# A change to a kernel

A Trainium2 kernel in raw Bass. Each change is traced through the code before it is run; then its result is given, and at the end why.

## The inputs

From the reference program:

~~~python
kernel_name = 'mk_sandwich_d1_jaxref_r8_aa481d'
_drawn_inputs = setup_inputs
def setup_inputs(seed: int=0):
    np.random.seed(seed)
    _w = jnp.asarray
    def _L0_attn_setup():
        import jax, jax.numpy as jnp
        import numpy as np
        B, N, C = (2, 256, 128)
        H = 16
        D = C // H
        key = jax.random.key(seed)
        ks = jax.random.split(key, 5)
        s = 0.02
        return {'x': jax.random.normal(ks[0], (B, N, C), dtype=jnp.float32), 'qkv_w': jax.random.normal(ks[1], (C, 3 * C), dtype=jnp.float32) * s, 'qkv_b': jax.random.normal(ks[2], (3 * C,), dtype=jnp.float32) * s, 'proj_w': jax.random.normal(ks[3], (C, C), dtype=jnp.float32) * s, 'proj_b': jax.random.normal(ks[4], (C,), dtype=jnp.float32) * s}
    _L0_attn_in = _L0_attn_setup()
    def _L0_ffn_setup():
        import jax, jax.numpy as jnp
        import numpy as np
        D_IN, D_HID = (128, 512)
        def _ternary(key, shape):
            return jax.random.randint(key, shape, -1, 2).astype(jnp.float32)
        def _tlin(x, w, s):
            return jnp.einsum('bsi,oi->bso', x, w) * s
        key = jax.random.key(seed)
        ks = jax.random.split(key, 12)
        inv = lambda fan: 1.0 / np.sqrt(fan).astype(np.float32)
        return {'x': jax.random.normal(ks[0], (4, 256, D_IN), dtype=jnp.float32), 'w1_w': _ternary(ks[1], (D_HID, D_IN)), 'w1_s': jax.random.uniform(ks[2], (D_HID,), dtype=jnp.float32) * inv(D_IN), 'w2_w': _ternary(ks[3], (D_HID, D_IN)), 'w2_s': jax.random.uniform(ks[4], (D_HID,), dtype=jnp.float32) * inv(D_IN), 'h1_w': _ternary(ks[5], (D_HID, D_HID)), 'h1_s': jax.random.uniform(ks[6], (D_HID,), dtype=jnp.float32) * inv(D_HID), 'h2_w': _ternary(ks[7], (D_HID, D_HID)), 'h2_s': jax.random.uniform(ks[8], (D_HID,), dtype=jnp.float32) * inv(D_HID), 'w3_w': _ternary(ks[9], (D_IN, D_HID)), 'w3_s': jax.random.uniform(ks[10], (D_IN,), dtype=jnp.float32) * inv(D_HID)}
    _L0_ffn_in = _L0_ffn_setup()
    _d = {'L0_attn_x': _L0_attn_in['x'], 'L0_attn_qkv_w': _L0_attn_in['qkv_w'], 'L0_attn_qkv_b': _L0_attn_in['qkv_b'], 'L0_attn_proj_w': _L0_attn_in['proj_w'], 'L0_attn_proj_b': _L0_attn_in['proj_b'], 'L0_ffn_w1_w': _L0_ffn_in['w1_w'], 'L0_ffn_w1_s': _L0_ffn_in['w1_s'], 'L0_ffn_w2_w': _L0_ffn_in['w2_w'], 'L0_ffn_w2_s': _L0_ffn_in['w2_s'], 'L0_ffn_h1_w': _L0_ffn_in['h1_w'], 'L0_ffn_h1_s': _L0_ffn_in['h1_s'], 'L0_ffn_h2_w': _L0_ffn_in['h2_w'], 'L0_ffn_h2_s': _L0_ffn_in['h2_s'], 'L0_ffn_w3_w': _L0_ffn_in['w3_w'], 'L0_ffn_w3_s': _L0_ffn_in['w3_s']}
    _x0 = _d['L0_attn_x']
    _d['L0_attn_x'] = jax.random.normal(jax.random.fold_in(jax.random.key(seed), 1), (16, 512, 128), dtype=_x0.dtype)
    del _x0
    return _d
def setup_inputs(seed=0):
    import zlib
    import numpy as np
    out = dict(_drawn_inputs(seed))
    spreads = {}
    factors = {}
    for name, (base, spread) in spreads.items():
        noise = np.random.default_rng([zlib.crc32(name.encode()), seed]).standard_normal(out[name].shape)
        drawn = base * np.exp(spread * noise) if base else spread * noise
        out[name] = jnp.asarray(drawn.astype(out[name].dtype))
    for name, factor in factors.items():
        out[name] = (out[name] * factor).astype(out[name].dtype)
    return out
~~~

## The kernel

This version passes the check below. Parts that the changes do not touch are left out, as marked.

~~~python
import concourse.bass as bass
from concourse import mybir
from contextlib import ExitStack
F32 = mybir.dt.float32
F32R = mybir.dt.float32r
ALU = mybir.AluOpType
ACT = mybir.ActivationFunctionType
AX = mybir.AxisListType
B, N, C, H = 16, 512, 128, 16
D = C // H
P = 128
NT = N // P
G = H // 4
HID = 512
HC = HID // P
QROWS = 3 * 4 * D
MROWS = 8
QUARTERS = 4 * G
LEAD = 6
SCALE = float(D) ** -0.5
EPS = 1e-5
LN_IN, LN_POST, LN_MID, LN_OUT = range(4)
FILLS = (
    [("w3", -3, "act", 1), ("w3T", -3, "dve", 1), ("h2_0", -2, "act", 0), ("xT", 1, "act", 1), ("q", 1, "act", 1),
     ("max1", 0, "act", 1), ("h2_1", -2, "act", 0), ("proj", -1, "act", 1), ("projT", -1, "dve", 1), ("h2_2", -2, "act", 0),
     ("h2_3", -2, "act", 0), ("k", 1, "act", 0), ("v", 1, "dve", 1), ("max2", 0, "act", 1), ("x2T", -1, "act", 0)]
    + [(f"{n}{o}", -1, e, bank) for o in range(HC) for n, e, bank in (("gate", "act", 1), ("up", "dve", 0))]
    + [("max3", 0, "act", 1), ("h1_0", -1, "act", 0), ("h1_1", -1, "act", 0), ("max0", 1, "act", 1),
       ("h1_2", -1, "act", 0), ("h1_3", -1, "act", 0)]
)
H2_STEPS = [(0, 4, 4), (1, 8, 4), (2, 12, 8), (3, 20, 4)]
H1_STEPS = [(0, 44, 4), (1, 48, 4), (2, 52, 8), (3, 60, 4)]
MAX_TURNED = {11: 1, 29: 2, 43: 3, 59: 4}
ORDER = [f[0] for f in FILLS]
STEADY = 4
def sT_bank(u):
    return u % 3 if u < 53 else 0 if u == 53 else (u - 1) % 3
def valid(j):
    return not isinstance(j, int) or 0 <= j < B
def fills_before(b, engine=None):
    if isinstance(b, int):
        return sum(valid(c + off) for c in range(-1, b) for _, off, e, _ in FILLS if engine in (None, e))
    each = sum(engine in (None, e) for _, _, e, _ in FILLS)
    return b * each + (fills_before(STEADY, engine) - STEADY * each)
def fill_count(b, name, engine=None):
    upto = FILLS[:ORDER.index(name) + 1]
    return fills_before(b, engine) + sum(valid(b + off) for _, off, e, _ in upto if engine in (None, e))
def bank_of(name):
    return FILLS[ORDER.index(name)][3]
def fill_engine(name):
    return FILLS[ORDER.index(name)][2]
def bank_user_before(b, name):
    at = ORDER.index(name)
    for n, off, _, _ in reversed(FILLS[:at]):
        if bank_of(n) == bank_of(name) and valid(b + off):
            return b, n
    if isinstance(b, int) and b <= -1:
        return None
    for n, off, _, _ in reversed(FILLS):
        if bank_of(n) == bank_of(name) and valid(b - 1 + off):
            return b - 1, n
    return None
def wait(eng, sem, value):
    if not isinstance(value, int) or value > 0:
        eng.wait_ge(sem, value)
def build(nc, x, qkv_w, qkv_b, proj_w, proj_b, w1_w, w1_s, w2_w, w2_s, h1_w, h1_s, h2_w, h2_s, w3_w, w3_s, out):
    ctx = ExitStack()
    with ctx:
        def sb(name, shape, dt=F32):
            return ctx.enter_context(nc.sbuf_tensor(name, shape, dt))
        def sem(name):
            return ctx.enter_context(nc.semaphore(name))
# ... lines 73 to 86 left out
        h2T = sb("h2T", [P, 2, HC, HID], F32R)
        w3T = sb("w3T", [P, 2, 1, HID], F32R)
        qkvp = sb("qkvp", [P, 2, 4 * C], F32R)
        qk_bias = sb("qk_bias", [P, 2])
# ... lines 91 to 102 left out
        y_out = sb("y_out", [P, NT, C])
        turned = sb("turned", [P, N])
        xT = sb("xT", [P, 2, N], F32R)
        x2T = xT
        q_split = sb("q_split", [P, 3, N], F32R)
        k_split = sb("k_split", [P, 3, N], F32R)
        v_tok = sb("v_tok", [P, NT, C])
        maxes = sb("maxes", [P, 2, NT, 4])
        max_split = sb("max_split", [P, 2, NT, MROWS])
# ... lines 112 to 116 left out
        proj_out = o_chan[:, 1, :]
        ffn_out = turned
        stats = [sb(f"stats{n}", [P, NT, 6]) for n in range(4)]
        mean_var = [sb(f"mean_var{n}", [P, NT, 2]) for n in range(4)]
        rstd = [sb(f"rstd{n}", [P, NT]) for n in range(4)]
        minus_half = sb("minus_half", [P, NT])
        sT_ps = ctx.enter_context(nc.psum_tensor("sT_ps", [P, 3, N], F32))
        s_ps = ctx.enter_context(nc.psum_tensor("s_ps", [P, 2, N], F32))
        o_ps = ctx.enter_context(nc.psum_tensor("o_ps", [P, N], F32))
        fill_ps = ctx.enter_context(nc.psum_tensor("fill_ps", [P, 2, N], F32))
# ... lines 127 to 143 left out
        pv_done = sem("pv_done")
        fill_done = sem("fill_done")
        exp_done = sem("exp_done")
        emptied = {"act": sem("emptied_act"), "dve": sem("emptied_dve")}
        tanh_done = sem("tanh_done")
        gelu_done = sem("gelu_done")
# ... lines 150 to 163 left out
        xT_split = sem("xT_split")
        x2_hi_done = sem("x2_hi_done")
        x2T_split = sem("x2T_split")
        q_hi_done = sem("q_hi_done")
        q_split_done = sem("q_split_done")
        k_hi_done = sem("k_hi_done")
        k_split_done = sem("k_split_done")
        v_placed = sem("v_placed")
        x_mid_done = sem("x_mid_done")
        x_mid_kept = sem("x_mid_kept")
# ... lines 174 to 182 left out
        def turned_weights():
            yield [pre[:, 0, P * o:P * o + P] for o in range(HC)], w1T, 0
            yield [pre[:, 1, P * o:P * o + P] for o in range(HC)], w2T, 0
            yield [pre[:, 2, P * k:P * k + P] for k in range(HC)], w3T, 0
            for src, dst in ((gated, h1T), (acts, h2T)):
                for k in range(HC):
                    yield [src[:, o, P * k:P * k + P] for o in range(HC)], dst, k
        TURNED = 3 + 2 * HC
        WEIGHT_STEP = 46
        block = ctx.enter_context(nc.Block())
        counted = {eng.engine: [eng.alloc_register(f"counted{n}") for n in range(1 + G)]
                   for eng in (nc.sync, nc.vector, nc.gpsimd)}
        def wait_apart(eng, *counts):
            ready = []
            for n, (q, v) in enumerate(counts):
                if not isinstance(v, int):
                    eng.reg_mov(counted[eng.engine][n], v)
                    v = counted[eng.engine][n]
                ready.append((q, v))
            eng.wait_ge(consts_pool, 6)
            for q, v in ready:
                wait(eng, q, v)
        def iterations(eng, body):
            for b in range(-1, STEADY):
                body(b)
            with eng.Fori(STEADY, B - 2) as b:
                body(b)
            for b in range(B - 2, B + 3):
                body(b)
        def score_tile(b, t):
            s = t + LEAD
            j = b + s // QUARTERS
            return j, s % QUARTERS // 4, s % 4
        @block.sync
        def _(sp):
# ... lines 218 to 236 left out
            def move_kq(j, g):
                if not valid(j):
                    return
                wait_apart(sp, (k_split_done, j + 1), (sT_done, (j - 1) * 64 + 16 * g + 16))
                sp.dma_start(q_rows[0:QROWS, g, :].bitcast(F32), q_split[32 * g:32 * g + 32].bitcast(F32)).then_inc(kq_moved[g], 16)
                for i in range(4):
                    h = 4 * g + i
                    sp.dma_start(k_rows[24 * i:24 * i + 24, h, :].bitcast(F32), k_split[D * h:D * h + D].bitcast(F32)).then_inc(kq_moved[g], 16)
            def move_o(j, g):
                if not valid(j):
                    return
                wait_apart(sp, (o_emptied, 4 * j + g + 1), (o_scaled, j),
                           *([(emptied["act"], fill_count(j, "x2T", "act"))] if valid(j - 1) else []))
                for i in range(4):
                    h = 4 * g + i
                    sp.dma_start(o_chan[D * h:D * h + D], o_group[32 * i:32 * i + 2 * D, :]).then_inc(o_moved, 16)
            def body(b):
                move_kq(b, 3)
                move_o(b - 1, 3)
                if valid(b + 2) and (not isinstance(b, int) or b + 2 >= 1):
                    wait_apart(sp, (emptied["act"], fill_count(b, "xT", "act")))
                    sp.dma_start(x_in[:], xr[b + 2]).then_inc(x_in_loaded, 16)
                if valid(b):
# ... lines 260 to 272 left out
        def _(pe):
# ... lines 274 to 277 left out
            def turn_weights(n, blocks):
                if n == 0:
                    pe.wait_ge(rows_loaded, 16 * 5)
                    for task in ("max3", "k"):
                        wait(pe, emptied["act"], fill_count(0, task, "act"))
                if n >= 2:
                    pe.wait_ge(w_lo, n)
                for c, src in enumerate(blocks):
                    last = nc.tensor.transpose(fill_ps[:, n % 2, P * c:P * c + P], src, ident[:])
                last.then_inc(wT_turned, 1)
            def begin(b, name):
                before = bank_user_before(b, name)
                if before:
                    e = fill_engine(before[1])
                    wait(pe, emptied[e], fill_count(*before, e))
                return fill_ps[:, bank_of(name), :]
            def split_product(bank, pairs, part=(0, 1)):
                terms = [(w, xs, u, v) for w, xs in pairs for u, v in ((0, 0), (1, 0), (0, 1))]
                n = len(terms)
                for a in range(part[0] * n // part[1], (part[0] + 1) * n // part[1]):
                    w, xs, u, v = terms[a]
                    last = nc.tensor.matmul(bank, w(u), xs(v), start=(a == 0), stop=(a == n - 1))
                return last
            def hidden(b, layer, w, src, plan, u):
                o, start, steps = next(c for c in plan if c[1] <= u < c[1] + c[2])
                name = f"{layer}_{o}"
                bank = begin(b, name) if u == start else fill_ps[:, bank_of(name), :]
                last = split_product(bank, [(lambda u, k=k: w[:, u, k, P * o:P * o + P], lambda v, k=k: src[:, v, k, :])
                                            for k in range(HC)], (u - start, steps))
                if u == start + steps - 1:
                    last.then_inc(fill_done, 1)
            def turn(b, name, src):
                bank = begin(b, name)
                for k in range(NT):
                    last = nc.tensor.transpose(bank[:, P * k:P * k + P], src(k), ident[:])
                last.then_inc(fill_done, 1)
            def fill(b, u):
                if isinstance(b, int) and b == 0 and WEIGHT_STEP <= u < WEIGHT_STEP + TURNED:
                    turn_weights(u - WEIGHT_STEP, list(turned_weights())[u - WEIGHT_STEP][0])
                if isinstance(b, int) and b == 0 and u == 59:
                    pe.wait_ge(w_lo, TURNED + 1)
                if u == 6 and valid(b - 3):
                    wait(pe, emptied["act"], fill_count(b, "w3", "act"))
                    turn(b, "w3T", lambda k: ffn_out[:, P * k:P * k + P])
                if u == 8 and valid(b + 1):
                    wait(pe, normed[LN_IN], 4 * (b + 2))
                    turn(b, "xT", lambda k: x_in[:, k, :])
                if u in (10, 24) and valid(b + 1):
                    wait(pe, xT_split, b + 2)
                    a = u // 24
                    split_product(begin(b, "qk"[a]), [(lambda u: qkvp[:, u, C * a:C * a + C], lambda v: xT[:, v, :])]).then_inc(fill_done, 1)
                if u in MAX_TURNED:
                    g = MAX_TURNED[u]
                    if valid(b + g // 4):
                        wait(pe, max_split_done, 4 * b + g + 1)
                        bank = begin(b, f"max{g % 4}")
                        for k in range(NT):
                            last = nc.tensor.transpose(bank[0:MROWS, P * k:P * k + P], max_split[:, g % 2, k, :], ident[:])
                        last.then_inc(fill_done, 1)
                if u == 16 and valid(b - 1):
                    wait(pe, oT_split, b)
                    split_product(begin(b, "proj"), [(lambda u: qkvp[:, u, 3 * C:4 * C], lambda v: oT[:, v, :])]).then_inc(fill_done, 1)
                if u == 18 and valid(b - 1):
                    wait(pe, emptied["act"], fill_count(b, "proj", "act"))
                    turn(b, "projT", lambda k: proj_out[:, P * k:P * k + P])
                if 4 <= u < 24 and valid(b - 2):
                    if u < 8:
                        wait(pe, *((hid_lo_dve, 3 * (b - 2) + u - 2) if u < 6 else (hid_lo_pool, 5 * (b - 2) + u - 2)))
                    hidden(b, "h2", h2T, hid_a, H2_STEPS, u)
                if 24 <= u < 28 and valid(b + 1):
                    k = u - 24
                    bank = begin(b, "v") if k == 0 else fill_ps[:, bank_of("v"), :]
                    last = split_product(bank[:, P * k:P * k + P],
                                         [(lambda u: xT[:, u, P * k:P * k + P], lambda v: qkvp[:, v, 2 * C:3 * C])])
                    if k == NT - 1:
                        last.then_inc(fill_done, 1)
                if u == 32 and valid(b - 1):
                    wait(pe, normed[LN_MID], 4 * b)
                    turn(b, "x2T", lambda k: mid_norm[:, k, :])
                if 35 <= u < 43 and valid(b - 1):
                    o = (u - 35) // 2
                    wait(pe, x2T_split, b)
                    name, w = (("up", w2T), ("gate", w1T))[u % 2]
                    split_product(begin(b, f"{name}{o}"), [(lambda u: w[:, u, 0, P * o:P * o + P], lambda v: x2T[:, v, :])]).then_inc(fill_done, 1)
                if u >= 44 and valid(b - 1):
                    if u < 47:
                        wait(pe, hid_lo_pool, 5 * (b - 1) + u - 43)
                    if u == 47:
                        wait(pe, hid_lo_dve, 3 * (b - 1) + 1)
                    hidden(b, "h1", h1T, hid_a, H1_STEPS, u)
                if u < 4 and valid(b - 3):
                    if u == 0:
                        wait(pe, last_lo_done, 2 * (b - 2))
                        begin(b, "w3")
                    last = split_product(fill_ps[:, bank_of("w3"), :], [(lambda u, k=k: w3T[:, u, 0, P * k:P * k + P],
                                                                         lambda v, k=k: hid_b[:, v, k, :]) for k in range(HC)],
                                         (u, 4))
                    if u == 3:
                        last.then_inc(fill_done, 1)
            def transposed_scores(b, t, i):
                g, kt, h, n = t // 4, t % 4, t // 4 * 4 + i, 64 * b + 4 * t + i
                if kt == 0 and i == 0:
                    at = (b - 1, "max0") if g == 0 else (b, f"max{g}")
                    wait(pe, emptied["act"], fill_count(*at, "act"))
                u = 4 * t + i
                wait(pe, exp_done, n + 1 - {53: 2, 54: 4, 55: 2, 56: 4}.get(u, 3))
                nc.tensor.matmul(sT_ps[:, sT_bank(u), :], k_rows[0:QROWS + MROWS, h, P * kt:P * kt + P],
                                 q_rows[0:QROWS + MROWS, g, :], start=True, stop=True).then_inc(sT_done, 1)
            def scores(b, t, i):
                j, g, qt = score_tile(b, t)
                if not valid(j):
                    return
                if qt == 0 and i == 0:
                    wait(pe, kq_moved[g], 80 * (j + 1))
                wait(pe, max_done, 64 * j + 16 * g + 4 * qt + i - 1)
                nc.tensor.matmul(s_ps[:, i % 2, :], q_rows[0:QROWS, g, P * qt:P * qt + P],
                                 k_rows[0:QROWS, 4 * g + i, :], start=True, stop=True).then_inc(s_done, 1)
            def outputs(j, t):
                if not valid(j):
                    return
                g, kt = t // 4, t % 4
                if kt == 0:
                    wait(pe, o_emptied, 4 * j + g)
                    wait(pe, v_placed, 4 * j + g + 1)
                wait(pe, exp_done, 64 * j + 4 * t + 4)
                for i in range(4):
                    last = nc.tensor.matmul(o_ps[32 * i:32 * i + 2 * D, :], v_cols[:, kt, 4 * g + i, :], probs[:, t % 2, i, :],
                                            start=(kt == 0), stop=(kt == 3))
                last.then_inc(pv_done, 1)
            def body(b):
                for t in range(QUARTERS):
                    for i in range(4):
                        if valid(b):
                            transposed_scores(b, t, i)
                        scores(b, t, i)
                        fill(b, 4 * t + i)
                    outputs(b - 1 if t == 0 else b, (t - 1) % QUARTERS)
            iterations(pe, body)
        @block.scalar
        def _(act):
            act.wait_ge(small_loaded, 16 * 8)
            def empty(b, name, dst, src=None, rows=P, **kw):
                act.wait_ge(fill_done, fill_count(b, name))
                src = fill_ps[0:rows, bank_of(name), :]
                nc.scalar.activation(dst, src, ACT.Identity, **kw).then_inc(emptied["act"], 1)
            def gelu(last):
                act.wait_ge(emptied["act"], last)
                for half in (slice(0, 2), slice(2, 4)):
                    nc.scalar.activation(acts[:, half, :], pre[:, half, :], ACT.Gelu).then_inc(gelu_done, 1)
            def empty_h2(b, o):
                empty(b, f"h2_{o}", pre[:, o, :], scale=sh2[:, o:o + 1])
            def empty_maxima(b, g):
                empty(b, f"max{g}", q_rows[QROWS:QROWS + MROWS, g, :], rows=MROWS)
            def other(b, u):
                if u == 0 and valid(b - 2):
                    if valid(b - 3):
                        wait(act, last_lo_done, 2 * (b - 2))
                    gelu(fill_count(b - 1, "h1_3", "act"))
                if u == 3 and valid(b - 3):
                    wait(act, x2T_split, min(b - 1, B) if isinstance(b, int) else b - 1)
                    empty(b, "w3", ffn_out[:], scale=s3[:, 0:1])
                if u == 7 and valid(b - 2):
                    empty_h2(b, 0)
                if u == 8 and valid(b + 1):
                    wait(act, x2T_split, b - 1)
                    empty(b, "xT", turned[:])
                if u == 10 and valid(b + 1):
                    wait(act, xT_split, b + 2)
                    empty(b, "q", turned[:], bias=qk_bias[:, 0:1])
                if u in MAX_TURNED:
                    g = MAX_TURNED[u]
                    if valid(b + g // 4):
                        empty_maxima(b, g % 4)
                if u == 16 and valid(b - 1):
                    empty(b, "proj", proj_out[:], bias=proj_bias[:, 0:1])
                if u in (11, 19, 23) and valid(b - 2):
                    empty_h2(b, {11: 1, 19: 2, 23: 3}[u])
                if u == 20 and valid(b - 2):
                    wait(act, x_mid_done, b - 1)
                    wait(act, out_added, b - 2)
                    nc.scalar.activation(x_kept[:], x_mid[:], ACT.Identity).then_inc(x_mid_kept, 1)
                if u == 24 and valid(b - 2):
                    gelu(fill_count(b, "h2_3", "act"))
                if u == 25 and valid(b + 1):
                    wait(act, q_split_done, b + 2)
                    empty(b, "k", turned[:], bias=qk_bias[:, 1:2])
                if u == 32 and valid(b - 1):
                    wait(act, k_split_done, min(b + 2, B) if isinstance(b, int) else b + 2)
                    empty(b, "x2T", turned[:])
                if u in (35, 37, 39, 41) and valid(b - 1):
                    o = (u - 35) // 2
                    empty(b, f"gate{o}", pre[:, o, :], scale=s1[:, o:o + 1])
                if u in (37, 39, 41, 43) and valid(b - 1):
                    o = (u - 37) // 2
                    act.wait_ge(emptied["act"], fill_count(b, f"gate{o}", "act"))
                    act.wait_ge(emptied["dve"], fill_count(b, f"up{o}", "dve"))
                    nc.scalar.activation(pre[:, o, :], pre[:, o, :], ACT.Tanh, scale=0.5).then_inc(tanh_done, 1)
                if u in (44, 45, 46, 48) and valid(b - 2):
                    k = min(u - 44, 3)
                    if k % 2 == 0:
                        wait(act, gelu_done, 4 * (b - 2) + 3 + k // 2)
                    nc.scalar.activation(hid_b[:, 0, k, :], acts[:, k, :], ACT.Identity).then_inc(last_hi_done, 1)
                if u in (47, 51, 59, 63) and valid(b - 1):
                    o = (47, 51, 59, 63).index(u)
                    empty(b, f"h1_{o}", pre[:, o, :], scale=sh1[:, o:o + 1])
            def body(b):
                for t in range(QUARTERS):
                    for i in range(4):
                        u = 4 * t + i
                        if valid(b):
                            if i == 0:
                                wait(act, pv_done, 16 * b + t - 1)
                            act.wait_ge(sT_done, 64 * b + u + 1)
                            nc.scalar.activation(probs[:, t % 2, i, :], sT_ps[:, sT_bank(u), :], ACT.Exp,
                                                 scale=SCALE).then_inc(exp_done, 1)
                        other(b, u)
            iterations(act, body)
        @block.vector
        def _(dve):
            nc.vector.memset(k_rows[:, 0:H // 2, :].bitcast(F32), 0.0).then_inc(zeros_dve, 1)
            nc.vector.memset(o_ps[:], 0.0).then_inc(zeros_dve, 1)
            dve.wait_ge(qkvp_loaded, 16 * 2)
            nc.vector.tensor_copy(qkvp[:, 0, :], pre[:, 3, :]).then_inc(w_hi, 1)
            dve.wait_ge(w_hi, 1)
            nc.vector.tensor_tensor(qkvp[:, 1, :], pre[:, 3, :], qkvp[:, 0, :].bitcast(F32), ALU.subtract).then_inc(w_lo, 1)
            def split_weights(n, dst, k):
                dve.wait_ge(wT_turned, n + 1)
                nc.vector.tensor_copy(dst[:, 0, k, :], fill_ps[:, n % 2, :]).then_inc(w_hi, 1)
                dve.wait_ge(w_hi, n + 2)
                nc.vector.tensor_tensor(dst[:, 1, k, :], fill_ps[:, n % 2, :], dst[:, 0, k, :].bitcast(F32), ALU.subtract).then_inc(w_lo, 1)
            def take_stats(ln, src, tiles=range(NT)):
                for k in tiles:
                    nc.vector.bn_stats(stats[ln][:, k, :], src[:, k, :]).then_inc(stats_done[ln], 1)
            def aggregate(ln, j):
                wait_apart(dve, (stats_done[ln], 4 * (j + 1)))
                for k in range(NT):
                    nc.vector.bn_aggr(mean_var[ln][:, k, :], stats[ln][:, k, :]).then_inc(mean_done[ln], 1)
            def normalise(ln, j, dst, src, tiles=range(NT)):
                dve.wait_ge(rstd_done[ln], j + 1)
                for k in tiles:
                    nc.vector.tensor_scalar(dst[:, k, :], src[:, k, :], mean_var[ln][:, k, 0:1], rstd[ln][:, k:k + 1],
                                            ALU.subtract, ALU.mult).then_inc(normed[ln], 1)
            def tokens(a):
                return a[:].rearrange("p (k c) -> p k c", c=C)
            def twice(a):
                return a[:].rearrange("p (a n) -> p a n", a=1).broadcast_to([P, 2, N])
            def empty_o(j, g):
                if not valid(j):
                    return
                dve.wait_ge(pv_done, 16 * j + 4 * g + 4)
                wait(dve, o_moved, 64 * (4 * j + g))
                nc.vector.tensor_copy(o_group[:], o_ps[:]).then_inc(o_emptied, 1)
            def split_hi(dst, src, part):
                nc.vector.tensor_copy(dst[:, 0, part, :], src[:, part, :]).then_inc(hid_hi_done, 1)
            def split_lo(dst, src, part):
                nc.vector.tensor_tensor(dst[:, 1, part, :], src[:, part, :], dst[:, 0, part, :].bitcast(F32), ALU.subtract).then_inc(hid_lo_dve, 1)
            def other(b, u):
                if isinstance(b, int) and b == 0 and WEIGHT_STEP <= u < WEIGHT_STEP + TURNED:
# ... lines 536 to 546 left out
                if u == 7 and valid(b - 3):
                    dve.wait_ge(fill_done, fill_count(b, "w3T"))
                    wait(dve, out_stored, 16 * (b - 3))
                    nc.vector.tensor_copy(y_out[:], tokens_of_bank("w3T")).then_inc(emptied["dve"], 1)
                if u == 4:
                    empty_o(b - 1, 3)
                if u in (20, 37, 52):
                    empty_o(b, (u - 20) // 16)
                if u in (12, 13) and valid(b - 3):
                    dve.wait_ge(emptied["dve"], fill_count(b, "w3T", "dve"))
                    take_stats(LN_OUT, y_out, range(2 * u - 24, 2 * u - 22))
                if u == 9 and valid(b + 1):
                    wait_apart(dve, (emptied["act"], fill_count(b, "xT", "act")))
                    nc.vector.tensor_copy(xT[:, 0, :], turned[:]).then_inc(x_hi_done, 1)
                if u == 13 and valid(b - 3):
                    aggregate(LN_OUT, b - 3)
                if 8 <= u < 12 and valid(b - 1):
                    dve.wait_ge(o_moved, 256 * b)
                    part = slice(P * (u - 8), P * (u - 7))
                    nc.vector.reciprocal(o_chan[:, 1, part], o_chan[:, 1, part]).then_inc(sums_inverted, 1)
                if u == 12 and valid(b - 1):
                    dve.wait_ge(sums_inverted, 4 * b)
                    nc.vector.tensor_tensor(o_chan[:, 0, :], o_chan[:, 0, :], o_chan[:, 1, :], ALU.mult).then_inc(o_scaled, 1)
                    wait_apart(dve, (o_scaled, b), (oT_split, b - 1))
                    nc.vector.tensor_copy(oT[:, 0, :], o_chan[:, 0, :]).then_inc(o_hi_done, 1)
                if u == 14 and valid(b + 1):
                    wait_apart(dve, (emptied["act"], fill_count(b, "q", "act")),
                               *((kq_moved[g], 80 * (b + 1)) for g in range(G)))
                    nc.vector.tensor_copy(q_split[:, 0:2, :], twice(turned)).then_inc(q_hi_done, 1)
                if u in (16, 17) and valid(b - 3):
                    normalise(LN_OUT, b - 3, y_out, y_out, range(2 * u - 32, 2 * u - 30))
                if u == 19 and valid(b - 1):
                    dve.wait_ge(fill_done, fill_count(b, "projT"))
                    nc.vector.tensor_copy(y_post[:], tokens_of_bank("projT")).then_inc(emptied["dve"], 1)
                    dve.wait_ge(emptied["dve"], fill_count(b, "projT", "dve"))
                    take_stats(LN_POST, y_post)
                if u == 20 and valid(b - 1):
                    aggregate(LN_POST, b - 1)
                if u in (22, 23) and valid(b - 1):
                    normalise(LN_POST, b - 1, y_post, y_post, range(2 * u - 44, 2 * u - 42))
                if u in (26, 27) and valid(b - 1):
                    dve.wait_ge(x_mid_done, b)
                    take_stats(LN_MID, x_mid, range(2 * u - 52, 2 * u - 50))
                if u == 28:
                    if valid(b - 1):
                        aggregate(LN_MID, b - 1)
                    if valid(b + 1):
                        dve.wait_ge(fill_done, fill_count(b, "v"))
                        wait(dve, v_placed, 4 * (b + 1))
                        nc.vector.tensor_copy(v_tok[:], tokens_of_bank("v")).then_inc(emptied["dve"], 1)
                if u == 29 and valid(b + 1):
                    wait_apart(dve, (emptied["act"], fill_count(b, "k", "act")))
                    nc.vector.tensor_copy(k_split[:, 0:3:2, :], twice(turned)).then_inc(k_hi_done, 1)
                if u in (30, 31) and valid(b - 1):
                    normalise(LN_MID, b - 1, mid_norm, x_mid, range(2 * u - 60, 2 * u - 58))
                if u == 33 and valid(b - 1):
                    wait_apart(dve, (emptied["act"], fill_count(b, "x2T", "act")))
                    nc.vector.tensor_copy(x2T[:, 0, :], turned[:]).then_inc(x2_hi_done, 1)
                if valid(b - 1) and 36 <= u <= 42 and u % 2 == 0:
                    o = (u - 36) // 2
                    dve.wait_ge(fill_done, fill_count(b, f"up{o}"))
                    dve.wait_ge(emptied["act"], fill_count(b, f"gate{o}", "act"))
                    nc.vector.scalar_tensor_tensor(out=gated[:, o, :], in0=fill_ps[:, bank_of(f"up{o}"), :], scalar=s2_half[:, o:o + 1],
                                                   in1=pre[:, o, :], op0=ALU.mult, op1=ALU.mult).then_inc(emptied["dve"], 1)
                if valid(b - 1) and 38 <= u <= 44 and u % 2 == 0:
                    o = (u - 38) // 2
                    wait(dve, tanh_done, 4 * (b - 1) + o + 1)
                    wait(dve, emptied["dve"], fill_count(b, f"up{o}", "dve"))
                    nc.vector.scalar_tensor_tensor(out=gated[:, o, :], in0=pre[:, o, :], scalar=1.0, in1=gated[:, o, :], op0=ALU.add,
                                                   op1=ALU.mult).then_inc(silu_done, 1)
                if valid(b - 1) and 39 <= u <= 45 and u % 2:
                    o = (u - 39) // 2
                    wait_apart(dve, (silu_done, 4 * (b - 1) + o + 1))
                    split_hi(hid_a, gated, slice(o, o + 1))
                    if o == HC - 1:
                        dve.wait_ge(hid_hi_done, 6 * (b - 1) + 4)
                        split_lo(hid_a, gated, slice(o, o + 1))
                if u in (48, 49) and valid(b + 2):
                    dve.wait_ge(x_in_loaded, 16 * (b + 3))
                    take_stats(LN_IN, x_in, range(2 * u - 96, 2 * u - 94))
                if u == 50 and valid(b + 2):
                    aggregate(LN_IN, b + 2)
                if u in (54, 56) and valid(b + 2):
                    normalise(LN_IN, b + 2, x_in, x_in, range(u - 54, u - 52))
            def tokens_of_bank(name):
                return fill_ps[:, bank_of(name), :].rearrange("p (k c) -> p k c", c=C)
            def maximum(b, t, i):
                j, g, qt = score_tile(b, t)
# ... lines 635 to 637 left out
                dve.wait_ge(s_done, n + 1)
                nc.vector.reduce_max(maxes[:, g % 2, qt, i:i + 1], s_ps[:, i % 2, :], AX.X).then_inc(max_done, 1)
                if (qt, i) == (3, 3):
                    hi = max_split[:, g % 2, :, 0:4].bitcast(F32R)
                    dve.wait_ge(max_done, n + 1)
                    nc.vector.tensor_scalar(hi, maxes[:, g % 2, :, :], -1.0, None, ALU.mult).then_inc(max_hi_done, 1)
                    dve.wait_ge(max_hi_done, 4 * j + g + 1)
                    nc.vector.scalar_tensor_tensor(out=max_split[:, g % 2, :, 4:8].bitcast(F32R), in0=maxes[:, g % 2, :, :], scalar=-1.0,
                                                   in1=max_split[:, g % 2, :, 0:4], op0=ALU.mult, op1=ALU.subtract).then_inc(max_split_done, 1)
            def body(b):
                for t in range(QUARTERS):
                    for i in range(4):
                        maximum(b, t, i)
                        other(b, 4 * t + i)
            dve.wait_ge(small_loaded, 16 * 8)
            nc.vector.tensor_scalar(s2_half[:], s2[:], 0.5, None, ALU.mult).then_inc(halved, 1)
            dve.wait_ge(halved, 1)
            dve.wait_ge(x_in_loaded, 16)
# ... lines 656 to 660 left out
        def _(pool):
# ... lines 662 to 665 left out
            pool_ops.memset(v_cols[:, :, :, 1:2 * D:2], 1.0).then_inc(consts_pool, 1)
            pool.wait_ge(consts_pool, 1)
            pool_ops.affine_select(out=ident[:], in_=ident[:], compare_op=ALU.not_equal, fill=1.0, base=0,
                                   pattern=[[-1, P]], channel_multiplier=1).then_inc(consts_pool, 1)
            pool_ops.memset(k_rows[:, H // 2:H, :].bitcast(F32), 0.0).then_inc(consts_pool, 1)
            pool.wait_ge(small_loaded, 16 * 8)
            def inverse_deviation(ln, j):
                wait_apart(pool, (mean_done[ln], 4 * (j + 1)))
                pool_ops.tensor_scalar(rstd[ln][:], mean_var[ln][:, :, 1], EPS, None, ALU.add).then_inc(eps_added[ln], 1)
                pool.wait_ge(eps_added[ln], j + 1)
                pool_ops.tensor_tensor(rstd[ln][:], rstd[ln][:], minus_half[:], ALU.pow).then_inc(rstd_done[ln], 1)
            def split(j, dst, src, hi_done, split_done):
                pool.wait_ge(hi_done, j + 1)
                pool_ops.tensor_tensor(dst[:, 1, :], src, dst[:, 0, :].bitcast(F32), ALU.subtract).then_inc(split_done, 1)
            def split_hidden(dst, src, part):
                return pool_ops.tensor_tensor(dst[:, 1, part, :], src[:, part, :], dst[:, 0, part, :].bitcast(F32), ALU.subtract)
            def place_v(j, g):
                if not valid(j):
                    return
                pool.wait_ge(emptied["dve"], fill_count(j - 1, "v", "dve"))
                wait(pool, pv_done, 16 * (j - 1) + 4 * g + 4)
                for kt in range(NT):
                    src = v_tok[:, kt, 32 * g:32 * g + 32].rearrange("p (h d) -> p h d", d=D)
                    bias = v_bias[:, 32 * g:32 * g + 32].rearrange("p (h d) -> p h d", d=D)
                    last = pool_ops.tensor_tensor(v_cols[:, kt, 4 * g:4 * g + 4, 0:2 * D:2], src, bias, ALU.add)
                last.then_inc(v_placed, 1)
            def body(b):
                if valid(b - 2):
                    pool.wait_ge(hid_hi_done, 6 * (b - 2) + 6)
                    for k in (2, 3):
                        split_hidden(hid_a, acts, slice(k, k + 1)).then_inc(hid_lo_pool, 1)
                place_v(b, 3)
                if valid(b + 1):
                    split(b + 1, xT, turned[:], x_hi_done, xT_split)
                if valid(b - 1):
                    split(b - 1, oT, o_chan[:, 0, :], o_hi_done, oT_split)
                if valid(b - 3):
                    inverse_deviation(LN_OUT, b - 3)
                if valid(b + 1):
                    pool.wait_ge(q_hi_done, b + 2)
                    pool_ops.tensor_tensor(q_split[:, 2, :], turned[:], q_split[:, 0, :].bitcast(F32), ALU.subtract).then_inc(q_split_done, 1)
                if valid(b - 3):
                    pool.wait_ge(normed[LN_OUT], 4 * (b - 2))
                    pool_ops.tensor_tensor(y_out[:], y_out[:], x_kept[:], ALU.add).then_inc(out_added, 1)
                if valid(b - 1):
                    inverse_deviation(LN_POST, b - 1)
                    pool.wait_ge(normed[LN_POST], 4 * b)
                    pool.wait_ge(x_res_loaded, 16 * b)
                    wait(pool, x_mid_kept, b - 1)
                    pool_ops.tensor_tensor(x_mid[:], y_post[:], x_res[:], ALU.add).then_inc(x_mid_done, 1)
                    inverse_deviation(LN_MID, b - 1)
                if valid(b + 1):
                    pool.wait_ge(k_hi_done, b + 2)
                    pool_ops.tensor_tensor(k_split[:, 1, :], turned[:], k_split[:, 0, :].bitcast(F32), ALU.subtract).then_inc(k_split_done, 1)
                if valid(b - 1):
                    split(b - 1, x2T, turned[:], x2_hi_done, x2T_split)
                place_v(b + 1, 0)
                if valid(b - 1):
                    for o in range(HC - 1):
                        pool.wait_ge(hid_hi_done, 6 * (b - 1) + o + 1)
                        split_hidden(hid_a, gated, slice(o, o + 1)).then_inc(hid_lo_pool, 1)
                place_v(b + 1, 1)
                if valid(b - 2):
                    for half in (0, 1):
                        pool.wait_ge(last_hi_done, 4 * (b - 2) + 2 * half + 2)
                        split_hidden(hid_b, acts, slice(2 * half, 2 * half + 2)).then_inc(last_lo_done, 1)
                if valid(b + 2):
                    inverse_deviation(LN_IN, b + 2)
                place_v(b + 1, 2)
            inverse_deviation(LN_IN, 0)
            iterations(pool, body)
INPUTS = ["L0_attn_x", "L0_attn_qkv_w", "L0_attn_qkv_b", "L0_attn_proj_w", "L0_attn_proj_b", "L0_ffn_w1_w", "L0_ffn_w1_s",
          "L0_ffn_w2_w", "L0_ffn_w2_s", "L0_ffn_h1_w", "L0_ffn_h1_s", "L0_ffn_h2_w", "L0_ffn_h2_s", "L0_ffn_w3_w", "L0_ffn_w3_s"]
def kernel(**inputs):
    import numpy as np
    import concourse.bacc as bacc
    from concourse.bass_utils import run_bass_kernel_spmd
    nc = bacc.Bacc("TRN2", target_bir_lowering=False, num_devices=1)
    arrays, args = {}, []
    for name in INPUTS:
        a = np.ascontiguousarray(inputs[name])
        arrays[f"in_{name}"] = a
        args.append(nc.dram_tensor(f"in_{name}", a.shape, mybir.dt.from_np(a.dtype), kind="ExternalInput").ap())
    args.append(nc.dram_tensor("out_x", (B, N, C), F32, kind="ExternalOutput").ap())
# ... lines 750 to 753 left out
~~~

## The check

Each version is built for the chip and then run in the instruction-level simulator with its race detector on. The run must end, and the outputs must be finite and agree with the reference within bounds. A version can fail by a data race, a semaphore race, a deadlock, NaN or inf, wrong values, a read of memory that it has not written, or a refusal by the build. The simulator fills memory that was never written with NaN and refuses most reads of bytes that still belong to an earlier tile.

## Change 1, to the kernel above

~~~diff
--- before.py
+++ after.py
@@ -21,16 +21,16 @@
 EPS = 1e-5
 LN_IN, LN_POST, LN_MID, LN_OUT = range(4)
 FILLS = (
-    [("w3", -3, "act", 1), ("w3T", -3, "dve", 1), ("h2_0", -2, "act", 0), ("xT", 1, "act", 1), ("q", 1, "act", 1),
-     ("max1", 0, "act", 1), ("h2_1", -2, "act", 0), ("proj", -1, "act", 1), ("projT", -1, "dve", 1), ("h2_2", -2, "act", 0),
-     ("h2_3", -2, "act", 0), ("k", 1, "act", 0), ("v", 1, "dve", 1), ("max2", 0, "act", 1), ("x2T", -1, "act", 0)]
+    [("w3", -3, "act", 1), ("w3T", -3, "dve", 1), ("h2_0", -2, "act", 0), ("xT", 1, "act", 1), ("max1", 0, "act", 1),
+     ("h2_1", -2, "act", 0), ("q", 1, "act", 1), ("proj", -1, "act", 1), ("projT", -1, "dve", 1), ("h2_2", -2, "act", 0),
+     ("k", 1, "act", 1), ("max2", 0, "act", 1), ("h2_3", -2, "act", 0), ("v", 1, "dve", 1), ("x2T", -1, "act", 0)]
     + [(f"{n}{o}", -1, e, bank) for o in range(HC) for n, e, bank in (("gate", "act", 1), ("up", "dve", 0))]
     + [("max3", 0, "act", 1), ("h1_0", -1, "act", 0), ("h1_1", -1, "act", 0), ("max0", 1, "act", 1),
        ("h1_2", -1, "act", 0), ("h1_3", -1, "act", 0)]
 )
-H2_STEPS = [(0, 4, 4), (1, 8, 4), (2, 12, 8), (3, 20, 4)]
+H2_STEPS = [(0, 4, 4), (1, 8, 4), (2, 12, 8), (3, 20, 8)]
 H1_STEPS = [(0, 44, 4), (1, 48, 4), (2, 52, 8), (3, 60, 4)]
-MAX_TURNED = {11: 1, 29: 2, 43: 3, 59: 4}
+MAX_TURNED = {11: 1, 27: 2, 43: 3, 59: 4}
 ORDER = [f[0] for f in FILLS]
 STEADY = 4
 def sT_bank(u):
@@ -322,7 +322,7 @@
                 if u == 8 and valid(b + 1):
                     wait(pe, normed[LN_IN], 4 * (b + 2))
                     turn(b, "xT", lambda k: x_in[:, k, :])
-                if u in (10, 24) and valid(b + 1):
+                if u in (12, 24) and valid(b + 1):
                     wait(pe, xT_split, b + 2)
                     a = u // 24
                     split_product(begin(b, "qk"[a]), [(lambda u: qkvp[:, u, C * a:C * a + C], lambda v: xT[:, v, :])]).then_inc(fill_done, 1)
@@ -340,12 +340,12 @@
                 if u == 18 and valid(b - 1):
                     wait(pe, emptied["act"], fill_count(b, "proj", "act"))
                     turn(b, "projT", lambda k: proj_out[:, P * k:P * k + P])
-                if 4 <= u < 24 and valid(b - 2):
+                if 4 <= u < 28 and valid(b - 2):
                     if u < 8:
                         wait(pe, *((hid_lo_dve, 3 * (b - 2) + u - 2) if u < 6 else (hid_lo_pool, 5 * (b - 2) + u - 2)))
                     hidden(b, "h2", h2T, hid_a, H2_STEPS, u)
-                if 24 <= u < 28 and valid(b + 1):
-                    k = u - 24
+                if 28 <= u < 32 and valid(b + 1):
+                    k = u - 28
                     bank = begin(b, "v") if k == 0 else fill_ps[:, bank_of("v"), :]
                     last = split_product(bank[:, P * k:P * k + P],
                                          [(lambda u: xT[:, u, P * k:P * k + P], lambda v: qkvp[:, v, 2 * C:3 * C])])
@@ -441,7 +441,7 @@
                 if u == 8 and valid(b + 1):
                     wait(act, x2T_split, b - 1)
                     empty(b, "xT", turned[:])
-                if u == 10 and valid(b + 1):
+                if u == 12 and valid(b + 1):
                     wait(act, xT_split, b + 2)
                     empty(b, "q", turned[:], bias=qk_bias[:, 0:1])
                 if u in MAX_TURNED:
@@ -450,15 +450,15 @@
                         empty_maxima(b, g % 4)
                 if u == 16 and valid(b - 1):
                     empty(b, "proj", proj_out[:], bias=proj_bias[:, 0:1])
-                if u in (11, 19, 23) and valid(b - 2):
-                    empty_h2(b, {11: 1, 19: 2, 23: 3}[u])
+                if u in (11, 19, 27) and valid(b - 2):
+                    empty_h2(b, {11: 1, 19: 2, 27: 3}[u])
                 if u == 20 and valid(b - 2):
                     wait(act, x_mid_done, b - 1)
                     wait(act, out_added, b - 2)
                     nc.scalar.activation(x_kept[:], x_mid[:], ACT.Identity).then_inc(x_mid_kept, 1)
-                if u == 24 and valid(b - 2):
+                if u == 28 and valid(b - 2):
                     gelu(fill_count(b, "h2_3", "act"))
-                if u == 25 and valid(b + 1):
+                if u == 24 and valid(b + 1):
                     wait(act, q_split_done, b + 2)
                     empty(b, "k", turned[:], bias=qk_bias[:, 1:2])
                 if u == 32 and valid(b - 1):
@@ -569,7 +569,7 @@
                     nc.vector.tensor_tensor(o_chan[:, 0, :], o_chan[:, 0, :], o_chan[:, 1, :], ALU.mult).then_inc(o_scaled, 1)
                     wait_apart(dve, (o_scaled, b), (oT_split, b - 1))
                     nc.vector.tensor_copy(oT[:, 0, :], o_chan[:, 0, :]).then_inc(o_hi_done, 1)
-                if u == 14 and valid(b + 1):
+                if u == 15 and valid(b + 1):
                     wait_apart(dve, (emptied["act"], fill_count(b, "q", "act")),
                                *((kq_moved[g], 80 * (b + 1)) for g in range(G)))
                     nc.vector.tensor_copy(q_split[:, 0:2, :], twice(turned)).then_inc(q_hi_done, 1)
@@ -590,18 +590,18 @@
                 if u == 28:
                     if valid(b - 1):
                         aggregate(LN_MID, b - 1)
-                    if valid(b + 1):
-                        dve.wait_ge(fill_done, fill_count(b, "v"))
-                        wait(dve, v_placed, 4 * (b + 1))
-                        nc.vector.tensor_copy(v_tok[:], tokens_of_bank("v")).then_inc(emptied["dve"], 1)
-                if u == 29 and valid(b + 1):
+                if u == 33 and valid(b + 1):
+                    dve.wait_ge(fill_done, fill_count(b, "v"))
+                    wait(dve, v_placed, 4 * (b + 1))
+                    nc.vector.tensor_copy(v_tok[:], tokens_of_bank("v")).then_inc(emptied["dve"], 1)
+                if u == 25 and valid(b + 1):
                     wait_apart(dve, (emptied["act"], fill_count(b, "k", "act")))
                     nc.vector.tensor_copy(k_split[:, 0:3:2, :], twice(turned)).then_inc(k_hi_done, 1)
                 if u in (30, 31) and valid(b - 1):
                     normalise(LN_MID, b - 1, mid_norm, x_mid, range(2 * u - 60, 2 * u - 58))
-                if u == 33 and valid(b - 1):
-                    wait_apart(dve, (emptied["act"], fill_count(b, "x2T", "act")))
-                    nc.vector.tensor_copy(x2T[:, 0, :], turned[:]).then_inc(x2_hi_done, 1)
+                if u == 32 and valid(b - 1):
+                    wait_apart(dve, (fill_done, fill_count(b, "x2T")))
+                    nc.vector.tensor_copy(x2T[:, 0, :], fill_ps[:, bank_of("x2T"), :]).then_inc(x2_hi_done, 1)
                 if valid(b - 1) and 36 <= u <= 42 and u % 2 == 0:
                     o = (u - 36) // 2
                     dve.wait_ge(fill_done, fill_count(b, f"up{o}"))
@@ -713,11 +713,13 @@
                     pool.wait_ge(x_res_loaded, 16 * b)
                     wait(pool, x_mid_kept, b - 1)
                     pool_ops.tensor_tensor(x_mid[:], y_post[:], x_res[:], ALU.add).then_inc(x_mid_done, 1)
-                    inverse_deviation(LN_MID, b - 1)
                 if valid(b + 1):
                     pool.wait_ge(k_hi_done, b + 2)
                     pool_ops.tensor_tensor(k_split[:, 1, :], turned[:], k_split[:, 0, :].bitcast(F32), ALU.subtract).then_inc(k_split_done, 1)
                 if valid(b - 1):
+                    inverse_deviation(LN_MID, b - 1)
+                if valid(b - 1):
+                    pool.wait_ge(emptied["act"], fill_count(b, "x2T", "act"))
                     split(b - 1, x2T, turned[:], x2_hi_done, x2T_split)
                 place_v(b + 1, 0)
                 if valid(b - 1):
~~~

### Trace

1. The hunks, in order.
- FILLS is reordered, and "k" moves from bank 0 to bank 1. This changes every `fill_count`, `bank_user_before`, `fill_done` and `emptied` count.
- h2_3 now spans u=20..27 in bank 0; max2 moves from u=29 to u=27.
- PE: q at 12, h2 range to 27, v at 28..31.
- ACT: q emptied at 12, k at 24, h2_3 at 27, Gelu of h2 at 28 (`pre`, `acts`, `gelu_done`).
- DVE: q_split at 15, k_split at 25, `v_tok` copy at 33. The x2T high copy moves to 32, reads `fill_ps` bank 0 and waits on `fill_done`.
- Pool: LN_MID rstd moves after the k split; a new wait on `emptied["act"]` precedes the x2T split.

2. Does PE increment `fill_done` in FILLS order? w3 ends at u=3, w3T at 6, h2_0 at 7, xT at 8. At u=11 the `MAX_TURNED` block precedes the h2 block, so max1 comes before h2_1. Then q 12, proj 16, projT 18, h2_2 19, k 24, max2 27, h2_3 27 (max block first again), v 31, x2T 32. This matches the list. The Trainium skill, "PSUM — Partial Sum Buffer", states that matmuls start and complete in program order, so the counts name the right products.

3. Does ACT empty in the same order? w3 3, h2_0 7, xT 8, max1 11, h2_1 11 (max block first), q 12, proj 16, h2_2 19, k 24, max2 27, h2_3 27, x2T 32. The order holds. DVE empties w3T 7, projT 19, v 33, up0 36, also in list order.

4. Bank hand-over through `begin`.
- Bank 1 runs w3, w3T, xT, max1, q, proj, projT, k, max2, v, gate0. Each waits on the emptying of the one before.
- k at 24 is written in bank 1 while h2_3 accumulates in bank 0, so its `start` clears no bits of the open group.
- h2_2 begins at u=12 and waits for h2_1 (ACT u=11). h2_3 begins at 20 and waits for h2_2 (ACT 19). x2T at 32 waits for h2_3 (ACT 27).
- h2_3 has 12 terms over 8 steps: `part[0] * 12 // 8` gives 0,1,3,4,6,7,9,10,12, so no step is empty.
- gate0 is issued at u=36 (odd index is gate: `(("up", w2T), ("gate", w1T))[u % 2]` gives gate at u=35, up at u=36). Corrected: gate0 is at u=35 and waits for DVE's v copy at u=33, which needs only v (PE 31) and `v_placed`. No cycle arises there.

5. The max2 timing. `score_tile` has s = t + 6, so group 2 of batch b covers s=8..11, t=2..5, u=8..23. DVE increments `max_split_done` at u=23, and PE waits for `4 * b + 3` at u=27. The wait is met. The ACT write to the maxima rows of `q_rows` group 2 is awaited by PE at u=32 through `fill_count(b, "max2", "act")`.

6. The new x2T read. In the passing code only ACT read bank 0 after the x2T transposes, and DVE read `turned` after `emptied["act"]`. The two readers are now:
- ACT u=32: `wait(act, k_split_done, ...)`, then `act.wait_ge(fill_done, fill_count(b, "x2T"))`, then `nc.scalar.activation(turned[:], fill_ps[0:128, 0, :], ACT.Identity)`.
- DVE u=32: `wait_apart(dve, (fill_done, fill_count(b, "x2T")))`, then `nc.vector.tensor_copy(x2T[:, 0, :], fill_ps[:, bank_of("x2T"), :])`.

Both read all 128 partitions and 512 columns of bank 0, and both are released by the same `fill_done` count. The first trip is b=1, since `valid(b - 1)` fails for b=-1 and b=0.

7. Does any wait put one read after the other?
- Before its copy DVE executes `maximum(b, 8, 0)`, which waits for `s_done` of scores issued by PE at u=32, ahead of `fill(b, 32)`. PE at that point has waited for `exp_done` up to n-2 and for `emptied["act"]` up to max2, both earlier than ACT's x2T step. The earlier DVE waits on `emptied["act"]` stop at k (u=25). So DVE does not follow ACT's read.
- ACT waits on `k_split_done` (Pool, after DVE u=25), `pv_done` and `sT_done` for u=32 (PE, issued before the x2T transposes), and `fill_done`. The x2T transposes waited on `normed[LN_MID]`, DVE u=31. Nothing ACT waits on comes after `x2_hi_done`.
- The added `pool.wait_ge(emptied["act"], fill_count(b, "x2T", "act"))` orders only Pool's read of `turned`.

The two reads are unordered on every trip b=1..16, unrolled or in the `Fori`. The same PSUM page states that two engines on one bank and quadrant collide, a ScalarE read against a VectorE read included, and that colliding readers get wrong data. This is a PSUM bank conflict.

8. The SBUF side of the same copy. `x2T = xT`, so DVE overwrites `xT[:, 0, :]`, which the v matmuls at u=28..31 read. The x2T fill count comes after v's in PE program order, so the wait on `fill_done` closes it. Pool's write of `xT[:, 1, :]` follows `x2_hi_done` and is covered by the same chain. The next writer of bank 0, up0 at u=36, waits `x2T_split` ≥ b, which follows `x2_hi_done`, and `begin` waits for ACT's read. That overwrite is ordered. A PSUM source for a DVE copy is legal.

9. `turned`. ACT writes q at 12 after `xT_split`, k at 24 after `q_split_done`, and x2T at 32 after `k_split_done`. Each semaphore follows the matching DVE high copy through Pool's wait. Pool reads k after `k_hi_done`, which follows `emptied["act"]` for k.

10. Deadlock from the earlier k? ACT at 24 needs `q_split_done`, which needs DVE u=15 and Pool's earlier steps; none depend on anything past u=15. Pool then waits `normed[LN_OUT]` (DVE 17), LN_POST (20, 23) and `x_mid_kept` (ACT 20), and adds `x_mid`. It next waits `k_hi_done` (DVE 25, which needs ACT 24) and `mean_done[LN_MID]` (DVE 28). DVE 30 needs that rstd. The chain runs forward in u. `k_split` is rewritten at DVE 25, after DVE 15 waited on all `kq_moved` at `80 * (b + 1)`.

11. The Gelu at 28 reads `pre` after `emptied["act"]` for h2_3. The `pre` write of gate0 at u=35 is on ACT, later, behind its `fill_done` wait for gate0, which PE issues only after `x2T_split`, and so after ACT's x2T emptying at u=32, which follows the Gelu. The DVE consumers of `gelu_done` early in `other` are in lines left out and are not judged; the printed ACT consumer at u=44 waits on `gelu_done`. At b=0, `turn_weights` waits for max3 and k; the last bank 0 user before u=46 is then max1 (ACT 11), covered by those counts.

12. Weighing. Counts, bank hand-overs and the wait graph close on printed lines. One fault remains: ACT and DVE both read `fill_ps` bank 0 at u=32 with no semaphore between them, first at b=1, and the missing order holds on every schedule. The doubt is whether the detector counts a read against a read; the check names PSUM bank conflicts among races. The forecast is a data race at the x2T copy.

Verdict before the run: it fails with a data race (chance of passing: 17 in 100).

### Result

The version failed with a data race.

~~~text
PsumBankConflict: PSUM bank conflict (core 0): Activation READ(fill_ps) and the earlier DVE READ(fill_ps) both use PSUM bank 6, partitions 0-31, and nothing orders them: the earlier instruction is DVE instruction #246 and engine Activation is only synchronized with DVE instructions through #244.
Prior Instruction I-7451 : DVE TensorCopy wait:S[fill_done]>=22 out=[dt.float32r@xT_set:[[1024, 128], [1, 512]]] in=[dt.float32@fill_ps_set:[[1024, 128], [1, 512]]]  update:S[x2_hi_done]++1
Current Instruction I-5436 : ACT Activation wait:S[fill_done]>=22 out=[dt.float32@turned_set:[[512, 128], [1, 512]]] in=[dt.float32@fill_ps_set:[[1024, 128], [1, 512]], 0, 1, 0] func=ActivationFunctionType.Identity  update:S[emptied_act]++1
~~~

## Trying a fix

Steps 6 and 7 found this. ACT I-5436 and DVE I-7451 both read `fill_ps` (bank 6) on `fill_done` >= 22, the x2T count at b=1; Activation is synchronized with DVE only through #244, not #246. DVE's copy needs ACT's `emptied["act"]` count.

~~~diff
--- before.py
+++ after.py
@@ -601,5 +601,5 @@
                     normalise(LN_MID, b - 1, mid_norm, x_mid, range(2 * u - 60, 2 * u - 58))
                 if u == 32 and valid(b - 1):
-                    wait_apart(dve, (fill_done, fill_count(b, "x2T")))
+                    wait_apart(dve, (emptied["act"], fill_count(b, "x2T", "act")))
                     nc.vector.tensor_copy(x2T[:, 0, :], fill_ps[:, bank_of("x2T"), :]).then_inc(x2_hi_done, 1)
                 if valid(b - 1) and 36 <= u <= 42 and u % 2 == 0:
~~~

At b=1 DVE now waits for 18 ACT emptyings, the last being the x2T read, so the copy still takes `fill_ps` directly but after it. ACT needs only Pool's k split, DVE up to u=31 and PE at u=32, so no cycle appears. PE's `x2T_split` wait keeps up0 behind the copy. The remaining risk is a second fault from the reordered fills or a left-out consumer of `gelu_done`. Chance of passing: 85 in 100.

The patched version passed the check.

The run confirms that ordering DVE's copy behind ACT's read clears the reported conflict with no second fault shown; the patched version was not run on a chip. The patch cures the fault and keeps the direct read from `fill_ps`. It gives up only the overlap of the two reads. Pool's `pool.wait_ge(emptied["act"], fill_count(b, "x2T", "act"))` is now redundant, since `x2_hi_done` already follows that count.

## Why change 1 failed

The rule that decides the case comes from the Trainium skill, "PSUM — Partial Sum Buffer": two engines that access one bank and quadrant at the same time collide, read against read included. Before the change, DVE read `turned` in SBUF after `emptied["act"]`, so ACT was the only reader of the x2T fill. A chip could be harmed too: by that page, overlapping reads raise `PSUM_COLLISION` and mostly return wrong data (not run on a chip).

The trace in hindsight. The forecast before the first run was right, and by the real cause; steps 6 and 7 decided it and hold. Step 1 is false in "This changes every `fill_count`": x2T, for one, stays fifteenth in FILLS, so its total count is unchanged. Step 11 is false in "the last bank 0 user before u=46 is then max1": max1 is `("max1", 0, "act", 1)`, bank 1, and at b=0 no fill of the changed list uses bank 0 before u=46. Step 12 is false in "the check names PSUM bank conflicts among races": the printed check names a data race and a semaphore race, but no bank conflict. The first result settles that step's doubt, since the detector does count a read against a read. The patched version passed, so the reordered fills hid no second fault that the check finds.

To carry over. When a change makes a second engine read a PSUM bank directly instead of reading the SBUF copy another engine made, check that semaphores order the two reads wherever both touch one bank and quadrant. A shared wait on the producer's count releases both at once and orders neither.
